# A change to a kernel

A Trainium2 kernel in raw Bass. Each change is traced through the code before it is run; then its result is given, and at the end why.

## The inputs

From the reference program:

~~~python
kernel_name = 'mk_xattn_seq_d1_seqx_r8_f6de38'
~~~

The reference program's inputs, by name, type and shape:

~~~text
x: float32 [32, 56, 512]
ctx_4096: float32 [32, 1500, 512]
mask_BxS2_ik0: int32 [32, 1500]
L0_xattn_Wq: float32 [512, 512]
L0_xattn_bq: float32 [512]
L0_xattn_Wk: float32 [512, 512]
L0_xattn_bk: float32 [512]
L0_xattn_Wv: float32 [512, 512]
L0_xattn_bv: float32 [512]
L0_xattn_Wo: float32 [512, 512]
L0_xattn_bo: float32 [512]
L0_xattn_ln_g: float32 [512]
L0_xattn_ln_b: float32 [512]
~~~

## The kernel

This version passes the check below. Parts that the changes do not touch are left out, as marked.

~~~python
from contextlib import ExitStack
import concourse.bass as bass
from concourse import mybir
F32 = mybir.dt.float32
F32R = mybir.dt.float32r
I32 = mybir.dt.int32
ALU = mybir.AluOpType
ACT = mybir.ActivationFunctionType
AX = mybir.AxisListType
P = 128
B, L, S, D = 32, 56, 1500, 512
NH, HD = 32, 16
KT = D // P
NG = 4
HG = NH // NG
SC = 125
NC_ = S // SC
NP = 6
SP_ = S // NP
NQ = 3
SQ = S // NQ
CQ = NC_ // NQ
NR = 3
NV = 3
DH = D // 2
HW = HG * L
HALF = HW // 2
VW = HD + 1
NQB = 4
BPB = B // NQB
ROWS = B * L
NT = ROWS // P
EPS = 1e-5
MASKED = -3.0e38
FLOOR = -1.0e38
MQ = HW // 4
def build_program(nc, ctxT, maskT, xT, x_rows, wqT, wkT, wvT, woT, bq, bk, bv_col, bo, ln_g,
                  ln_b, ident_in, head_mask_in, den_sel_in, q_scratch, att_scratch, out):
    with ExitStack() as ctx:
        def sb(name, shape, dt=F32):
            return ctx.enter_context(nc.sbuf_tensor(name + "_sb", shape, dt))
        def psum(name, shape):
            return ctx.enter_context(nc.psum_tensor(name, shape, F32))
        def sem(name):
            return ctx.enter_context(nc.semaphore(name))
        s_buf = sb("s_buf", [P, 2, NC_, HW])
        k_a = sb("k_a", [P, S], F32R)
        k_b = sb("k_b", [P, S], F32R)
        v_sb = sb("v_sb", [P, NC_, NH, VW])
        qd_hi = sb("qd_hi", [P, 2, 2, HALF], F32R)
        qd_lo = sb("qd_lo", [P, 2, 2, HALF], F32R)
        q_raw = sb("q_raw", [P, NG, 2, L])
        q_hi = sb("q_hi", [P, NG, 2, L], F32R)
        q_lo = sb("q_lo", [P, NG, 2, L])
        mx = sb("mx", [P, 2, HW])
        mx_one = sb("mx_one", [P, HW])
        col_max = sb("col_max", [MQ, 4])
        diag_hi = sb("diag_hi", [MQ, 4, MQ], F32R)
        diag_lo = sb("diag_lo", [MQ, 4, MQ], F32R)
        col_hi = sb("col_hi", [MQ, 4], F32R)
        col_lo = sb("col_lo", [MQ, 4])
        mask_i = sb("mask_i", [P, NC_], I32)
        mask_bias = sb("mask_bias", [P, NC_])
        o_raw = sb("o_raw", [P, 2 * L])
        o_rec = sb("o_rec", [P, 2 * L])
# ... lines 66 to 69 left out
        head_mask = sb("head_mask", [P, 4])
# ... lines 71 to 73 left out
        bk_sb = sb("bk_sb", [P, KT])
        bv_sb = sb("bv_sb", [P, NG, 2])
        with ExitStack() as projections:
            def sb_proj(name, shape, dt=F32):
                return projections.enter_context(nc.sbuf_tensor(name + "_sb", shape, dt))
# ... lines 79 to 85 left out
        wo_out = sb("wo_out", [P, KT, D])
        bo_out = sb("bo_out", [P, D])
        assert 4 * (KT + 1) * D <= 4 * NR * KT * SP_
        att = sb("att", [P, KT, ROWS])
# ... lines 90 to 100 left out
        wv_raw = stage[:, KT * D:2 * KT * D]
        wq_raw = stage[:, 2 * KT * D:3 * KT * D].rearrange("p (k n) -> p k n", k=KT)
        NX = BPB * L
        x_at = 3 * KT * D
        x_raw = stage[:, x_at:x_at + 2 * KT * NX].rearrange("p (s k n) -> p s k n", s=2, k=KT)
        q_stage = v_sb[:, :, :, :].rearrange("p c h w -> p (c h w)")[:, 0:4 * NX].rearrange(
            "p (s n) -> p s n", s=4)
        ps_k = psum("ps_k", [P, 512])
        ps_v = psum("ps_v", [P, 512])
        ps_score = [psum(f"ps_score{i}", [P, 512]) for i in range(4)]
        ps_o = psum("ps_o", [P, 512])
        ps_max = psum("ps_max", [P, 512])
        weights_loaded = sem("weights_loaded")
        wq_loaded = sem("wq_loaded")
        consts_loaded = sem("consts_loaded")
        x_loaded = [sem(f"x_loaded{i}") for i in range(2)]
# ... lines 117 to 122 left out
        q_stored = [sem(f"q_stored{i}") for i in range(4)]
        raw_loaded = [sem(f"raw_loaded{i}") for i in range(NR)]
        batch_loaded = sem("batch_loaded")
        c_hi_ready = sem("c_hi_ready")
        c_lo_ready = sem("c_lo_ready")
        q_hi_ready = sem("q_hi_ready")
# ... lines 129 to 132 left out
        k_hi_ready = sem("k_hi_ready")
        k_lo_ready = sem("k_lo_ready")
        vproj_done = sem("vproj_done")
        v_ready = sem("v_ready")
        scores_done = sem("scores_done")
        s_ready = sem("s_ready")
# ... lines 139 to 161 left out
        y_ready = sem("y_ready")
# ... lines 163 to 168 left out
        yg_ready = sem("yg_ready")
        yo_ready = sem("yo_ready")
        out_stored = sem("out_stored")
        NMAX = 6
        SH = 4
        NSH = NC_ // SH
        QDMA = 32
        BATCH_DMA = QDMA + 16
        NT_ATT = (0, 4, NT - 1, NT)
        assert (NT - 1) * P <= (B - 1) * L
        NB = 6
        EX = 8
        block = ctx.enter_context(nc.Block())
        @block.sync
        def _(sp):
            sp.dma_start(wq_raw, wqT.rearrange("p (k n) -> p k n", k=KT)).then_inc(wq_loaded, 16)
            sp.dma_start(x_raw[:, 0], xT[0]).then_inc(x_loaded[0], 16)
            for dst, src in ((ident[:, :], ident_in), (head_mask[:, :], head_mask_in),
                             (den_sel[:, :], den_sel_in), (bq_sb[:, :], bq), (bk_sb[:, :], bk),
                             (bv_sb[:, :, :], bv_col.rearrange("p (g s) -> p g s", g=NG))):
                sp.dma_start(dst, src).then_inc(consts_loaded, 16)
            sp.dma_start(x_raw[:, 1], xT[1]).then_inc(x_loaded[1], 16)
            sp.dma_start(wk_raw, wkT).then_inc(weights_loaded, 16)
            sp.dma_start(wv_raw, wvT).then_inc(weights_loaded, 16)
            def load_piece(b, i, first):
                if not (first and i < NR):
                    sp.wait_ge(c_hi_ready, b * NP + (i + 1 - NR))
                    sp.wait_ge(c_lo_ready, b * NP + (i + 1 - NR))
                sp.dma_start(raw[:, i % NR], ctxT[bass.ds(b, 1), i].rearrange(
                    "o p k n -> (o p) k n")).then_inc(raw_loaded[i % NR], 16)
            def load_queries(b, first):
                if not first:
                    sp.wait_ge(q_lo_ready, b)
                    sp.wait_ge(mask_ready, b)
                for half in range(2):
                    sp.dma_start(q_raw[64 * half:64 * half + 64], q_scratch[bass.ds(b, 1)].rearrange(
                        "o p g s l -> (o p) g s l")).then_inc(batch_loaded, 16)
                sp.dma_start(mask_i[0:SC, :], maskT[bass.ds(b, 1)].rearrange(
                    "o p c -> (o p) c")).then_inc(batch_loaded, 16)
            def store_attention(b):
                sp.wait_ge(o_ready, (b + 1) * NG)
                for j in range(4):
                    sp.dma_start(
                        att_scratch[:, j, :, bass.ds(b, 1)].rearrange("s d o l -> d s (o l)"),
                        o_out[32 * j:32 * j + HD].rearrange("p g s l -> p (g s) l"),
                    ).then_inc(att_stored, 16)
            for i in range(NR):
                load_piece(0, i, True)
            for n in range(NQB):
                for g in range(NG):
                    i = n * NG + g
                    sp.wait_ge(q_evicted, i + 1)
                    for s in range(2):
                        sp.dma_start(
                            q_scratch[n * BPB:(n + 1) * BPB, :, g, s].rearrange("b p l -> p b l"),
                            q_stage[64 * s:64 * s + 64, i % 4].rearrange("p (b l) -> p b l", b=BPB),
                        ).then_inc(q_stored[i % 4], 16)
                if n + 2 < NQB:
                    sp.wait_ge(qproj_done, (n + 1) * NG)
                    sp.dma_start(x_raw[:, n % 2], xT[n + 2]).then_inc(x_loaded[n % 2], 16)
                if n == 0:
                    for i in range(4):
                        sp.wait_ge(q_stored[i], 32)
                    load_queries(0, True)
                if n == 2:
                    for i in range(NR, NP):
                        load_piece(0, i, True)
            for i in range(4):
                sp.wait_ge(q_stored[i], 32 * NQB)
            for i in range(NP):
                if i == NR:
                    load_queries(1, False)
                load_piece(1, i, False)
            with sp.Fori(1, B - 1) as b:
                store_attention(b - 1)
# ... lines 244 to 249 left out
            sp.wait_ge(c_lo_ready, B * NP)
            sp.dma_start(wo_out[:, :, :], woT.rearrange("p (k n) -> p k n", k=KT)).then_inc(wo_loaded, 16)
            sp.dma_start(bo_out[:, :], bo.partition_broadcast(P)).then_inc(wo_loaded, 16)
            def load_att(i):
                rows = slice(NT_ATT[i] * P, NT_ATT[i + 1] * P)
                sp.dma_start(att[:, :, rows], att_scratch.rearrange(
                    "(k s) j d b l -> (s j d) k (b l)", k=KT)[:, :, rows]).then_inc(att_loaded[i], 16)
            def load_x(i):
                tiles = slice(i * (NT // 2), (i + 1) * (NT // 2))
                sp.dma_start(y[:, tiles], x_rows.rearrange("(i p) n -> p i n", p=P)[:, tiles]).then_inc(
                    x_in[i], 16)
            sp.wait_ge(kproj_done, B * NG * NQ)
            sp.wait_ge(vproj_done, B * NG * NV)
            sp.wait_ge(att_stored, 64 * (B - 1))
# ... lines 264 to 272 left out
            def store_tiles(n, count):
                sp.wait_ge(yo_ready, n + count)
                sp.dma_start(out[bass.ds(n * P, count * P)].rearrange("(i p) n -> p i n", p=P),
                             y[:, bass.ds(n, count)]).then_inc(out_stored, 16)
            with sp.Fori(0, NT // 2 - 1) as i:
                store_tiles(i * 2, 2)
# ... lines 279 to 282 left out
        def _(pe):
            pe.wait_ge(wq_loaded, 16)
            for n in range(NQB):
                pe.wait_ge(x_loaded[n % 2], 16 * (n // 2 + 1))
                for g in range(NG):
                    i = n * NG + g
                    if i >= 4:
                        pe.wait_ge(q_evicted, i - 3)
                    for k in range(KT):
                        mm = nc.tensor.matmul(ps_score[i % 4][:, 0:NX], wq_raw[:, k, g * P:(g + 1) * P],
                                              x_raw[:, n % 2, k], start=(k == 0), stop=(k == KT - 1))
                    mm.then_inc(qproj_done, 1)
            pe.wait_ge(consts_loaded, 96)
            pe.wait_ge(memsets_done, 3)
            pe.wait_ge(weights_split_hi, 2)
            pe.wait_ge(weights_split_lo, 2)
            def project_k(t, b, g, q, first, between=None):
# ... lines 300 to 302 left out
                if not (first and g == 0 and q == 0):
                    pe.wait_ge(k_lo_ready, t * NQ + q)
                bank = ps_k[:, 0:SQ]
                keys = slice(q * SQ, (q + 1) * SQ)
                cols = slice(g * P, (g + 1) * P)
                for k in range(KT):
# ... lines 309 to 312 left out
                    mm = nc.tensor.matmul(bank, wk_lo[:, k, cols], c_hi[:, k, keys], start=False,
                                          stop=(k == KT - 1))
                mm.then_inc(kproj_done, 1)
            def project_v(t, g, n, first):
                if not (first and g == 0 and n == 0):
                    pe.wait_ge(v_ready, t * NV + n)
                half = slice((g // 2) * DH, (g // 2 + 1) * DH)
                for c in range(2):
# ... lines 321 to 323 left out
                    for k in range(KT):
                        hi, lo = c_hi[:, k, keys], c_lo[:, k, keys]
                        nc.tensor.matmul(bank, hi, wv_hi[:, k, half], start=(k == 0), stop=False)
                        nc.tensor.matmul(bank, hi, wv_lo[:, k, half], start=False, stop=False)
                        mm = nc.tensor.matmul(bank, lo, wv_hi[:, k, half], start=False,
                                              stop=(k == KT - 1))
                mm.then_inc(vproj_done, 1)
            def scores(t, g, c, first):
                if c == 0:
                    pe.wait_ge(qd_ready, t + 1)
                if c % CQ == 0:
                    pe.wait_ge(k_hi_ready, 2 * (t * NQ + c // CQ + 1))
                    pe.wait_ge(k_lo_ready, t * NQ + c // CQ + 1)
                if not (first and g == 0 and c < 4):
                    pe.wait_ge(s_ready, t * NC_ + c - 3)
                bank = ps_score[c % 4]
                for s, kk in enumerate((k_a, k_b)):
                    w = kk[:, c * SC:(c + 1) * SC]
                    o = bank[0:SC, s * HALF:(s + 1) * HALF]
                    nc.tensor.matmul(o, w, qd_hi[:, g % 2, s], start=True, stop=False)
                    mm = nc.tensor.matmul(o, w, qd_lo[:, g % 2, s], start=False, stop=True)
                mm.then_inc(scores_done, 1)
            def max_transposes(t):
                pe.wait_ge(max_step, (t + 1) * NMAX)
                if not (isinstance(t, int) and t == 0):
                    pe.wait_ge(shifted, t * NSH)
                for i in range(4):
                    mm = nc.tensor.transpose(ps_max[0:MQ, i * SC:(i + 1) * SC],
                                             mx_one[0:SC, i * MQ:(i + 1) * MQ], ident[0:SC, 0:SC])
                mm.then_inc(maxT_done, 1)
            def max_spread(t):
                pe.wait_ge(diag_ready, t + 1)
                top = ps_max[0:SC, 0:HW]
                nc.tensor.matmul(top, ones[0:MQ, 0:SC], diag_hi[:, :, :].rearrange("p a n -> p (a n)"),
                                 start=True, stop=False)
                nc.tensor.matmul(top, ones[0:MQ, 0:SC], diag_lo[:, :, :].rearrange("p a n -> p (a n)"),
                                 start=False, stop=True).then_inc(spread_done, 1)
            def times_v(t, g, c):
                if c == 0:
# ... lines 363 to 377 left out
                if c == NC_ - 1:
                    mm.then_inc(pv_done, 1)
            def denominators(t):
                pe.wait_ge(o_raw_ready, t + 1)
                nc.tensor.matmul(ps_o[:, 2 * L:4 * L], den_sel[:, :], o_raw[:, :], start=True,
                                 stop=True, skip_group_check=True).then_inc(den_done, 1)
            def step(b, g, first):
                t = b * NG + g
                begun = not (first and g == 0)
                ended = not (first and g < 2)
                project_k(t, b, g, 0, first)
                if not (first and g < 3):
                    denominators(t - 3)
                project_v(t, g, 0, first)
                project_k(t, b, g, 1, first, between=t - 1 if begun else None)
                project_v(t, g, 1, first)
                if begun:
                    max_spread(t - 1)
                project_k(t, b, g, 2, first)
                project_v(t, g, 2, first)
                for c0 in range(0, NC_, SH):
                    for c in range(c0, c0 + SH):
                        if ended:
                            times_v(t - 2, (g - 2) % NG, c)
                    for c in range(c0, c0 + SH):
                        scores(t, g, c, first)
            for g in range(NG):
                step(0, g, True)
            with pe.Fori(1, B) as b:
                for g in range(NG):
                    step(b, g, False)
            def out_tile(n, bank):
                for k in range(KT):
                    mm = nc.tensor.matmul(bank[:, :], att[:, k, n * P:(n + 1) * P], wo_out[:, k],
                                          start=(k == 0), stop=(k == KT - 1))
                mm.then_inc(out_done, 1)
            banks = [ps_k, ps_v] + ps_score
            last = B * NG - 1
            pe.wait_ge(wo_loaded, 32)
            pe.wait_ge(att_loaded[0], 16)
            pe.wait_ge(k_lo_ready, B * NG * NQ)
            out_tile(0, banks[0])
            denominators(last - 2)
            for c in range(NC_):
                times_v(last - 1, NG - 2, c)
            max_transposes(last)
            denominators(last - 1)
            pe.wait_ge(v_ready, B * NG * NV)
            out_tile(1, banks[1])
            max_spread(last)
            pe.wait_ge(s_ready, B * NG * NC_)
            out_tile(2, banks[2])
            for c in range(NC_):
# ... lines 431 to 435 left out
            out_tile(5, banks[5])
            pe.wait_ge(y_ready, 1)
            out_tile(6, banks[0])
            pe.wait_ge(y_ready, 2)
            out_tile(7, banks[1])
            for n in range(NB + 2, NT - 2):
                pe.wait_ge(y_ready, n - 1)
                out_tile(n, banks[n % 2])
            pe.wait_ge(y_ready, NT - 3)
            out_tile(NT - 2, banks[0])
            pe.wait_ge(att_loaded[2], 16)
            pe.wait_ge(y_ready, NT - 2)
            out_tile(NT - 1, banks[1])
        @block.scalar
        def _(act):
            def split_hi(b, i, first):
                act.wait_ge(raw_loaded[i % NR], (b * 2 + i // NR + 1) * 16)
                if not first:
                    act.wait_ge(kproj_done, (b * NG - 1) * NQ + i // 2 + 1)
                    if i >= NV:
                        act.wait_ge(vproj_done, (b * NG - 1) * NV + i - NV + 1)
                nc.scalar.copy(c_hi[:, :, i * SP_:(i + 1) * SP_], raw[:, i % NR]).then_inc(c_hi_ready, 1)
            act.wait_ge(consts_loaded, 96)
            nc.scalar.mul(bq_scaled[:, :], bq_sb[:, :], HD ** -0.5).then_inc(bq_ready, 1)
            act.wait_ge(bq_ready, 1)
            for i in range(NQB * NG):
                if i == 4:
                    act.wait_ge(weights_loaded, 32)
                    nc.scalar.copy(wk_hi[:, :, :].rearrange("p k n -> p (k n)"), wk_raw).then_inc(weights_split_hi, 1)
                if i == 5:
                    nc.scalar.copy(wv_hi[:, :, :].rearrange("p k n -> p (k n)"), wv_raw).then_inc(weights_split_hi, 1)
                if i >= 6 and i % 2 == 0 and i < 12:
                    split_hi(0, (i - 6) // 2, True)
                act.wait_ge(qproj_done, i + 1)
                if i >= 4:
                    act.wait_ge(q_stored[i % 4], 32 * (i // 4))
                nc.scalar.activation(q_stage[:, i % 4], ps_score[i % 4][:, 0:NX], ACT.Identity,
                                     bias=bq_scaled[:, i % NG:i % NG + 1],
                                     scale=HD ** -0.5).then_inc(q_evicted, 1)
            def round_queries(b):
                act.wait_ge(batch_loaded, (b + 1) * BATCH_DMA)
                if not (isinstance(b, int) and b == 0):
                    act.wait_ge(qd_ready, b * NG)
                nc.scalar.copy(q_hi[:, :, :, :], q_raw[:, :, :, :]).then_inc(q_hi_ready, 1)
            def evict_k_hi(t, g, q, first):
                act.wait_ge(kproj_done, t * NQ + q + 1)
                if not (first and g == 0) and q == 0:
                    act.wait_ge(scores_done, t * NC_)
                cols = slice(q * SQ, (q + 1) * SQ)
                bank = ps_k
                nc.scalar.activation(k_a[0:64, cols], bank[0:64, 0:SQ], ACT.Identity,
                                     bias=bk_sb[0:64, g:g + 1]).then_inc(k_hi_ready, 1)
                nc.scalar.activation(k_b[64:128, cols], bank[64:128, 0:SQ], ACT.Identity,
                                     bias=bk_sb[64:128, g:g + 1]).then_inc(k_hi_ready, 1)
            def exps(t, g, i):
                act.wait_ge(shifted, t * NSH + i + 1)
                part = s_buf[0:SC, g % 2, i * SH:(i + 1) * SH]
                nc.scalar.activation(part, part, ACT.Exp).then_inc(exp_done, 1)
            def evict_v(t, g, n, first):
                act.wait_ge(vproj_done, t * NV + n + 1)
                if not first and g % 2 == 0 and n == 0:
                    act.wait_ge(pv_done, t - 2)
                c = (g % 2) * 2 * NV + 2 * n
                heads = slice((g // 2) * (NH // 2), (g // 2 + 1) * (NH // 2))
                nc.scalar.copy(v_sb[0:SC, c:c + 2, heads, 0:HD], ps_v[0:SC, :].rearrange(
                    "p (c h d) -> p c h d", c=2, d=HD)).then_inc(v_ready, 1)
            def evict_scores(t, b, g, c0, c1):
                if g == 0 and c0 == 0:
                    act.wait_ge(mask_ready, b + 1)
                for c in range(c0, c1):
                    act.wait_ge(scores_done, t * NC_ + c + 1)
                    nc.scalar.activation(s_buf[0:SC, g % 2, c], ps_score[c % 4][0:SC, 0:HW],
                                         ACT.Identity, bias=mask_bias[0:SC, c:c + 1]).then_inc(s_ready, 1)
            for i in range(NR, NP):
                split_hi(0, i, True)
            round_queries(0)
            def step(b, g, first, last):
                t = b * NG + g
                begun = not (first and g == 0)
                if g == 0 and not first:
                    split_hi(b, 4, False)
                    split_hi(b, 5, False)
                evict_k_hi(t, g, 0, first)
                evict_v(t, g, 0, first)
                if g == 3 and not last:
                    round_queries(b + 1)
                    split_hi(b + 1, 0, False)
                    split_hi(b + 1, 1, False)
                evict_k_hi(t, g, 1, first)
                evict_v(t, g, 1, first)
                if g == 3 and not last:
                    split_hi(b + 1, 2, False)
                if begun:
                    exps(t - 1, (g - 1) % NG, 0)
                evict_k_hi(t, g, 2, first)
                if g == 3 and not last:
                    split_hi(b + 1, 3, False)
                if begun:
                    exps(t - 1, (g - 1) % NG, 1)
                evict_v(t, g, 2, first)
                evict_scores(t, b, g, 0, EX)
                if begun:
                    exps(t - 1, (g - 1) % NG, 2)
                evict_scores(t, b, g, EX, NC_)
            act.wait_ge(weights_split_lo, 2)
            act.wait_ge(memsets_done, 3)
            for g in range(NG):
                step(0, g, True, False)
# ... lines 544 to 550 left out
            def root(n, s):
                act.wait_ge(mv_ready, n + 1)
                nc.scalar.activation(std[:, s:s + 1], mv[:, s, 1:2], ACT.Sqrt,
                                     bias=eps[:, :]).then_inc(std_ready, 1)
            def scale(n, s):
                act.wait_ge(nmean_ready, n + 1)
                row = y[:, bass.ds(n, 1)].rearrange("p a n -> p (a n)")
                nc.scalar.activation(row, row, ACT.Identity, bias=nmean[:, s:s + 1],
                                     scale=rstd[:, s:s + 1]).then_inc(yn_ready, 1)
            act.wait_ge(eps_set, 1)
            root(0, 0)
            with act.Fori(0, NT // 2 - 1) as i:
# ... lines 563 to 570 left out
        def _(dve):
            nc.vector.memset(ps_o[:, :], 0.0).then_inc(memsets_done, 1)
            nc.vector.memset(ones[:, :].bitcast(F32), 1.0).then_inc(memsets_done, 1)
            for hi, lo, w, n in ((wk_hi, wk_lo, wk_raw, 1), (wv_hi, wv_lo, wv_raw, 2)):
                dve.wait_ge(weights_split_hi, n)
                nc.vector.tensor_tensor(lo[:, :, :].rearrange("p k n -> p (k n)"), w,
                                        hi[:, :, :].rearrange("p k n -> p (k n)").bitcast(F32),
                                        ALU.subtract).then_inc(weights_split_lo, 1)
            for i in range(4):
                dve.wait_ge(q_stored[i], 32 * NQB)
            nc.vector.memset(v_sb[:, :, :, HD:VW], 1.0).then_inc(memsets_done, 1)
            def evict_k_lo(t, g, q):
                dve.wait_ge(k_hi_ready, 2 * (t * NQ + q) + 1)
                cols = slice(q * SQ, (q + 1) * SQ)
                bank = ps_k
                nc.vector.scalar_tensor_tensor(
                    out=k_a[64:128, cols], in0=bank[0:64, 0:SQ], scalar=bk_sb[0:64, g:g + 1],
                    in1=k_a[0:64, cols].bitcast(F32), op0=ALU.add, op1=ALU.subtract)
                dve.wait_ge(k_hi_ready, 2 * (t * NQ + q) + 2)
                nc.vector.scalar_tensor_tensor(
                    out=k_b[0:64, cols], in0=bank[64:128, 0:SQ], scalar=bk_sb[64:128, g:g + 1],
                    in1=k_b[64:128, cols].bitcast(F32), op0=ALU.add, op1=ALU.subtract).then_inc(k_lo_ready, 1)
            def chunk_max(t, g, first):
                part = s_buf[0:SC, g % 2]
                acc = mx[0:SC]
                for i in range(5):
                    if i == 4 and not (first and g < 2):
                        take_output(t - 2)
                    dve.wait_ge(s_ready, t * NC_ + 2 * i + 4)
                    if i:
                        dve.wait_ge(max_step, t * NMAX + i)
                    nc.vector.tensor_tensor(acc, part[:, 2 * i + 2:2 * i + 4], acc if i else part[:, 0:2],
                                            ALU.max).then_inc(max_step, 1)
            def last_max(t):
                acc = mx[0:SC]
                if not (isinstance(t, int) and t == 0):
                    dve.wait_ge(maxT_done, t)
                dve.wait_ge(max_step, t * NMAX + 5)
                nc.vector.scalar_tensor_tensor(out=mx_one[0:SC], in0=acc[:, 0], scalar=FLOOR, in1=acc[:, 1],
                                               op0=ALU.max, op1=ALU.max).then_inc(max_step, 1)
            def mask_to_bias(b):
                dve.wait_ge(batch_loaded, (b + 1) * BATCH_DMA)
                if not (isinstance(b, int) and b == 0):
                    dve.wait_ge(s_ready, b * NG * NC_)
                nc.vector.tensor_scalar(mask_bias[0:SC, :], mask_i[0:SC, :], 0, MASKED, ALU.is_equal,
                                        ALU.mult).then_inc(mask_ready, 1)
            def partition_max(t):
                dve.wait_ge(maxT_done, t + 1)
                nc.vector.tensor_reduce(col_max[:, :], ps_max[0:MQ, 0:4 * SC].rearrange(
                    "p (a n) -> p a n", a=4), AX.X, ALU.max).then_inc(colmax_ready, 1)
                dve.wait_ge(colmax_ready, t + 1)
                nc.vector.tensor_copy(col_hi[:, :], col_max[:, :]).then_inc(colhi_ready, 1)
                for dst, src in ((diag_hi, col_hi[:, :].bitcast(F32)), (diag_lo, col_lo[:, :])):
                    if dst is diag_hi:
                        dve.wait_ge(colhi_ready, t + 1)
                        nc.vector.tensor_tensor(col_lo[:, :], col_max[:, :], src,
                                                ALU.subtract).then_inc(collo_ready, 1)
                    else:
                        dve.wait_ge(collo_ready, t + 1)
# ... lines 630 to 633 left out
            def shift(t, g):
                dve.wait_ge(spread_done, t + 1)
                top = ps_max[0:SC, 0:HW].unsqueeze(1).to_broadcast([SC, SH, HW])
                for i in range(NSH):
                    part = s_buf[0:SC, g % 2, i * SH:(i + 1) * SH]
                    nc.vector.tensor_tensor(part, part, top, ALU.subtract).then_inc(shifted, 1)
            def take_output(t):
                dve.wait_ge(pv_done, t + 1)
                if not (isinstance(t, int) and t == 0):
                    dve.wait_ge(mul_ready, t)
                nc.vector.tensor_copy(o_raw[:, :], ps_o[:, 0:2 * L]).then_inc(o_raw_ready, 1)
            def normalise(t, g, b):
                dve.wait_ge(den_done, t + 1)
                nc.vector.reciprocal(o_rec[:, :], ps_o[:, 2 * L:4 * L]).then_inc(rec_ready, 1)
                dve.wait_ge(rec_ready, t + 1)
                nc.vector.tensor_tensor(o_mul[:, :], o_raw[:, :], o_rec[:, :], ALU.mult).then_inc(mul_ready, 1)
                dve.wait_ge(mul_ready, t + 1)
                if g == 0 and not (isinstance(b, int) and b == 0):
                    dve.wait_ge(att_stored, b * 64)
                nc.vector.tensor_tensor(
                    o_out[:, g], o_mul[:, :].rearrange("p (s l) -> p s l", s=2),
                    bv_sb[:, g].unsqueeze(2).to_broadcast([P, 2, L]), ALU.add).then_inc(o_ready, 1)
            def step(b, g, first, last):
                t = b * NG + g
                begun = not (first and g == 0)
                evict_k_lo(t, g, 0)
                if begun:
                    last_max(t - 1)
                if not (first and g < 3):
                    normalise(t - 3, (g - 3) % NG, b if g == 3 else b - 1)
                if begun:
                    partition_max(t - 1)
                evict_k_lo(t, g, 1)
                if begun:
                    shift(t - 1, (g - 1) % NG)
                evict_k_lo(t, g, 2)
                chunk_max(t, g, first)
                if g == 3 and not last:
                    mask_to_bias(b + 1)
# ... lines 673 to 678 left out
            for g in range(NG):
                step(B - 1, g, False, True)
            last = B * NG - 1
            normalise(last - 2, NG - 3, B - 1)
            last_max(last)
            partition_max(last)
            take_output(last - 1)
            shift(last, NG - 1)
            normalise(last - 1, NG - 2, B - 1)
            banks = [ps_k, ps_v] + ps_score
            def tile_sum(n, s, bank):
                row = y[:, bass.ds(n, 1)].rearrange("p a n -> p (a n)")
                dve.wait_ge(out_done, n + 1)
                dve.wait_ge(xb_ready, n + 1)
                nc.vector.tensor_tensor(row, bank[:, :], row, ALU.add).then_inc(y_ready, 1)
                dve.wait_ge(wo_loaded, 32)
                dve.wait_ge(y_ready, n + 1)
                nc.vector.bn_stats(stats[:, :], row).then_inc(stats_ready, 1)
                dve.wait_ge(wo_loaded, 32)
                dve.wait_ge(stats_ready, n + 1)
                nc.vector.bn_aggr(mv[:, s], stats[:, :]).then_inc(mv_ready, 1)
            def tile_scale(n, s):
                dve.wait_ge(std_ready, n + 1)
                nc.vector.reciprocal(rstd[:, s:s + 1], std[:, s:s + 1]).then_inc(rstd_ready, 1)
                dve.wait_ge(rstd_ready, n + 1)
                nc.vector.scalar_tensor_tensor(
                    out=nmean[:, s:s + 1], in0=mv[:, s, 0:1], scalar=-1.0, in1=rstd[:, s:s + 1],
                    op0=ALU.mult, op1=ALU.mult).then_inc(nmean_ready, 1)
            def tile_gain(n):
                row = y[:, bass.ds(n, 1)].rearrange("p a n -> p (a n)")
                dve.wait_ge(yn_ready, n + 1)
                nc.vector.tensor_tensor(row, row, g_out[:, :], ALU.mult).then_inc(yg_ready, 1)
            dve.wait_ge(vproj_done, B * NG * NV)
            nc.vector.memset(eps[:, :], EPS).then_inc(eps_set, 1)
            tile_sum(0, 0, banks[0])
            tile_sum(1, 1, banks[1])
# ... lines 715 to 735 left out
        def _(pool):
            def split_lo(b, i):
                pool.wait_ge(c_hi_ready, b * NP + i + 1)
                keys = slice(i * SP_, (i + 1) * SP_)
                nc.gpsimd.tensor_tensor(c_lo[:, :, keys], raw[:, i % NR], c_hi[:, :, keys].bitcast(F32),
                                        ALU.subtract).then_inc(c_lo_ready, 1)
            def split_queries(b):
                pool.wait_ge(q_hi_ready, b + 1)
                nc.gpsimd.tensor_tensor(q_lo[:, :, :, :], q_raw[:, :, :, :], q_hi[:, :, :, :].bitcast(F32),
                                        ALU.subtract).then_inc(q_lo_ready, 1)
            def query_blocks(t, b, g, first):
                if not (first and g < 2):
                    pool.wait_ge(scores_done, (t - 1) * NC_)
                pool.wait_ge(q_lo_ready, b + 1)
                for dst, src in ((qd_hi, q_hi), (qd_lo, q_lo)):
                    for s in range(2):
                        q = src[:, g, s] if src is q_lo else src[:, g, s].bitcast(F32)
                        last = nc.gpsimd.tensor_tensor(
                            dst[:, g % 2, s].rearrange("p (h l) -> p h l", h=4),
                            q.unsqueeze(1).to_broadcast([P, 4, L]),
                            head_mask[:, :].unsqueeze(2).to_broadcast([P, 4, L]), ALU.mult)
                last.then_inc(qd_ready, 1)
            pool.wait_ge(consts_loaded, 96)
            for i in range(NP):
                split_lo(0, i)
            split_queries(0)
            query_blocks(0, 0, 0, True)
            def step(b, g, first, last):
                t = b * NG + g
                if g == 0 and not first:
                    split_lo(b, 4)
                    split_lo(b, 5)
                if g < 3:
                    query_blocks(t + 1, b, g + 1, first)
                elif not last:
                    split_queries(b + 1)
                    query_blocks(t + 1, b + 1, 0, False)
                    for i in range(4):
                        split_lo(b + 1, i)
# ... lines 775 to 781 left out
            def add_bo(i):
                pair = y[:, bass.ds(i * 2, 2)]
                nc.gpsimd.tensor_tensor(pair, pair, bo_out[:, :].unsqueeze(1).to_broadcast([P, 2, D]),
                                        ALU.add).then_inc(xb_ready, 2)
            def add_ln_b(n):
                row = y[:, bass.ds(n, 1)].rearrange("p a n -> p (a n)")
                pool.wait_ge(yg_ready, n + 1)
                nc.gpsimd.tensor_tensor(row, row, b_out[:, :], ALU.add).then_inc(yo_ready, 1)
            pool.wait_ge(wo_loaded, 32)
            pool.wait_ge(x_in[0], 16)
# ... lines 792 to 799 left out
def kernel(x, ctx_4096, mask_BxS2_ik0, L0_xattn_Wq, L0_xattn_bq, L0_xattn_Wk, L0_xattn_bk,
# ... lines 801 to 804 left out
    def c(a):
        return np.ascontiguousarray(a)
    def weight(w):
        return c(np.asarray(w).T.reshape(KT, P, D).transpose(1, 0, 2).reshape(P, KT * D))
    def column(v):
        return c(np.asarray(v).reshape(KT, P).T)
    x = np.asarray(x)
    context = np.asarray(ctx_4096)
    rows = np.arange(P)
    head_mask = ((rows[:, None] % 64) // HD == np.arange(4)[None, :]).astype(np.float32)
# ... lines 815 to 818 left out
    arrays = {
# ... lines 820 to 826 left out
        "bo": c(L0_xattn_bo), "ln_g": c(L0_xattn_ln_g), "ln_b": c(L0_xattn_ln_b),
        "ident": np.eye(P, dtype=np.float32), "head_mask": head_mask, "den_sel": den_sel,
    }
    nc = bacc.Bacc("TRN2", target_bir_lowering=False, num_devices=1)
    ap = {n: nc.dram_tensor(n, a.shape, mybir.dt.from_np(a.dtype), kind="ExternalInput").ap()
          for n, a in arrays.items()}
    q_scratch = nc.dram_tensor("q_scratch", (B, 64, NG, 2, L), F32, kind="Internal").ap()
    att_scratch = nc.dram_tensor("att_scratch", (NG * 2, 4, HD, B, L), F32, kind="Internal").ap()
    out = nc.dram_tensor("out", (ROWS, D), F32, kind="ExternalOutput").ap()
    build_program(nc, ap["ctxT"], ap["maskT"], ap["xT"], ap["x_rows"], ap["wqT"], ap["wkT"],
                  ap["wvT"], ap["woT"], ap["bq"], ap["bk"], ap["bv_col"], ap["bo"], ap["ln_g"],
                  ap["ln_b"], ap["ident"], ap["head_mask"], ap["den_sel"], q_scratch, att_scratch, out)
    r = run_bass_kernel_spmd(nc, [arrays], core_ids=[0])
    return r.results[0]["out"].reshape(B, L, D)
~~~

## The check

Each version is built for the chip and then run in the instruction-level simulator with its race detector on. The run must end, and the outputs must be finite and agree with the reference within bounds. A version can fail by a data race, a semaphore race, a deadlock, NaN or inf, wrong values, a read of memory that it has not written, or a refusal by the build. The simulator fills memory that was never written with NaN and refuses most reads of bytes that still belong to an earlier tile. The race detector takes semaphore waits and drains, with what follows from them, as order. Queue order serves between TensorE's matmuls and transposes, except in the row-tile case below; on another engine it does not order a compute instruction's write after an earlier compute instruction's read, whatever the distance. It also counts as data races, when nothing orders them, two engines on one PSUM bank and 32-partition quadrant, reads included; two matmuls from different row tiles of one tiling mode into one bank and quadrant; and two Pool instructions in which different Q7 cores both read or both write the same 16 partitions, the cores being counted from each operand's start partition. A wait on an engine's compute instruction covers its earlier compute instructions. Most reads of SBUF or PSUM bytes last written under another tensor's name are refused, padding included.

## Change 1, to the kernel above

~~~diff
--- before.py
+++ after.py
@@ -44,14 +44,14 @@
         def sem(name):
             return ctx.enter_context(nc.semaphore(name))
         s_buf = sb("s_buf", [P, 2, NC_, HW])
-        k_a = sb("k_a", [P, S], F32R)
-        k_b = sb("k_b", [P, S], F32R)
+        k_hi = sb("k_hi", [P, S], F32R)
+        k_lo = sb("k_lo", [P, S], F32R)
         v_sb = sb("v_sb", [P, NC_, NH, VW])
-        qd_hi = sb("qd_hi", [P, 2, 2, HALF], F32R)
-        qd_lo = sb("qd_lo", [P, 2, 2, HALF], F32R)
-        q_raw = sb("q_raw", [P, NG, 2, L])
-        q_hi = sb("q_hi", [P, NG, 2, L], F32R)
-        q_lo = sb("q_lo", [P, NG, 2, L])
+        qd_hi = sb("qd_hi", [P, 2, HALF], F32R)
+        qd_lo = sb("qd_lo", [P, 2, HALF], F32R)
+        q_raw = sb("q_raw", [P, NG, L])
+        q_hi = sb("q_hi", [P, NG, L], F32R)
+        q_lo = sb("q_lo", [P, NG, L])
         mx = sb("mx", [P, 2, HW])
         mx_one = sb("mx_one", [P, HW])
         col_max = sb("col_max", [MQ, 4])
@@ -107,7 +107,7 @@
             "p (s n) -> p s n", s=4)
         ps_k = psum("ps_k", [P, 512])
         ps_v = psum("ps_v", [P, 512])
-        ps_score = [psum(f"ps_score{i}", [P, 512]) for i in range(4)]
+        ps_score = [psum(f"ps_score{i}", [P, 2, 512]) for i in range(2)]
         ps_o = psum("ps_o", [P, 512])
         ps_max = psum("ps_max", [P, 512])
         weights_loaded = sem("weights_loaded")
@@ -172,8 +172,7 @@
         NMAX = 6
         SH = 4
         NSH = NC_ // SH
-        QDMA = 32
-        BATCH_DMA = QDMA + 16
+        BATCH_DMA = 32
         NT_ATT = (0, 4, NT - 1, NT)
         assert (NT - 1) * P <= (B - 1) * L
         NB = 6
@@ -200,9 +199,8 @@
                 if not first:
                     sp.wait_ge(q_lo_ready, b)
                     sp.wait_ge(mask_ready, b)
-                for half in range(2):
-                    sp.dma_start(q_raw[64 * half:64 * half + 64], q_scratch[bass.ds(b, 1)].rearrange(
-                        "o p g s l -> (o p) g s l")).then_inc(batch_loaded, 16)
+                sp.dma_start(q_raw[:, :, :], q_scratch[bass.ds(b, 1)].rearrange(
+                    "o p g l -> (o p) g l")).then_inc(batch_loaded, 16)
                 sp.dma_start(mask_i[0:SC, :], maskT[bass.ds(b, 1)].rearrange(
                     "o p c -> (o p) c")).then_inc(batch_loaded, 16)
             def store_attention(b):
@@ -218,23 +216,21 @@
                 for g in range(NG):
                     i = n * NG + g
                     sp.wait_ge(q_evicted, i + 1)
-                    for s in range(2):
-                        sp.dma_start(
-                            q_scratch[n * BPB:(n + 1) * BPB, :, g, s].rearrange("b p l -> p b l"),
-                            q_stage[64 * s:64 * s + 64, i % 4].rearrange("p (b l) -> p b l", b=BPB),
-                        ).then_inc(q_stored[i % 4], 16)
+                    sp.dma_start(q_scratch[n * BPB:(n + 1) * BPB, :, g].rearrange("b p l -> p b l"),
+                                 q_stage[:, i % 4].rearrange("p (b l) -> p b l", b=BPB),
+                                 ).then_inc(q_stored[i % 4], 16)
                 if n + 2 < NQB:
                     sp.wait_ge(qproj_done, (n + 1) * NG)
                     sp.dma_start(x_raw[:, n % 2], xT[n + 2]).then_inc(x_loaded[n % 2], 16)
                 if n == 0:
                     for i in range(4):
-                        sp.wait_ge(q_stored[i], 32)
+                        sp.wait_ge(q_stored[i], 16)
                     load_queries(0, True)
                 if n == 2:
                     for i in range(NR, NP):
                         load_piece(0, i, True)
             for i in range(4):
-                sp.wait_ge(q_stored[i], 32 * NQB)
+                sp.wait_ge(q_stored[i], 16 * NQB)
             for i in range(NP):
                 if i == NR:
                     load_queries(1, False)
@@ -289,7 +285,7 @@
                     if i >= 4:
                         pe.wait_ge(q_evicted, i - 3)
                     for k in range(KT):
-                        mm = nc.tensor.matmul(ps_score[i % 4][:, 0:NX], wq_raw[:, k, g * P:(g + 1) * P],
+                        mm = nc.tensor.matmul(ps_score[i % 4 // 2][:, i % 2, 0:NX], wq_raw[:, k, g * P:(g + 1) * P],
                                               x_raw[:, n % 2, k], start=(k == 0), stop=(k == KT - 1))
                     mm.then_inc(qproj_done, 1)
             pe.wait_ge(consts_loaded, 96)
@@ -332,16 +328,16 @@
                 if c == 0:
                     pe.wait_ge(qd_ready, t + 1)
                 if c % CQ == 0:
-                    pe.wait_ge(k_hi_ready, 2 * (t * NQ + c // CQ + 1))
                     pe.wait_ge(k_lo_ready, t * NQ + c // CQ + 1)
-                if not (first and g == 0 and c < 4):
-                    pe.wait_ge(s_ready, t * NC_ + c - 3)
-                bank = ps_score[c % 4]
-                for s, kk in enumerate((k_a, k_b)):
-                    w = kk[:, c * SC:(c + 1) * SC]
-                    o = bank[0:SC, s * HALF:(s + 1) * HALF]
-                    nc.tensor.matmul(o, w, qd_hi[:, g % 2, s], start=True, stop=False)
-                    mm = nc.tensor.matmul(o, w, qd_lo[:, g % 2, s], start=False, stop=True)
+                if c % 2 == 0 and not (first and g == 0 and c < 4):
+                    pe.wait_ge(s_ready, t * NC_ + c - 2)
+                keys = slice(c * SC, (c + 1) * SC)
+                for n, (kk, qd) in enumerate(((k_hi, qd_hi), (k_hi, qd_lo), (k_lo, qd_hi))):
+                    for s in range(2):
+                        rows = slice(64 * s, 64 * s + 64)
+                        mm = nc.tensor.matmul(
+                            ps_score[c // 2 % 2][0:SC, s, c % 2 * HALF:(c % 2 + 1) * HALF],
+                            kk[rows, keys], qd[rows, g % 2], start=(n == 0), stop=(n == 2))
                 mm.then_inc(scores_done, 1)
             def max_transposes(t):
                 pe.wait_ge(max_step, (t + 1) * NMAX)
@@ -408,10 +404,10 @@
                     step(b, g, False)
             def out_tile(n, bank):
                 for k in range(KT):
-                    mm = nc.tensor.matmul(bank[:, :], att[:, k, n * P:(n + 1) * P], wo_out[:, k],
+                    mm = nc.tensor.matmul(bank, att[:, k, n * P:(n + 1) * P], wo_out[:, k],
                                           start=(k == 0), stop=(k == KT - 1))
                 mm.then_inc(out_done, 1)
-            banks = [ps_k, ps_v] + ps_score
+            banks = [ps_k[:, :], ps_v[:, :]] + [ps_score[i][:, j] for i in range(2) for j in range(2)]
             last = B * NG - 1
             pe.wait_ge(wo_loaded, 32)
             pe.wait_ge(att_loaded[0], 16)
@@ -468,25 +464,22 @@
                     split_hi(0, (i - 6) // 2, True)
                 act.wait_ge(qproj_done, i + 1)
                 if i >= 4:
-                    act.wait_ge(q_stored[i % 4], 32 * (i // 4))
-                nc.scalar.activation(q_stage[:, i % 4], ps_score[i % 4][:, 0:NX], ACT.Identity,
+                    act.wait_ge(q_stored[i % 4], 16 * (i // 4))
+                nc.scalar.activation(q_stage[:, i % 4], ps_score[i % 4 // 2][:, i % 2, 0:NX], ACT.Identity,
                                      bias=bq_scaled[:, i % NG:i % NG + 1],
                                      scale=HD ** -0.5).then_inc(q_evicted, 1)
             def round_queries(b):
                 act.wait_ge(batch_loaded, (b + 1) * BATCH_DMA)
                 if not (isinstance(b, int) and b == 0):
                     act.wait_ge(qd_ready, b * NG)
-                nc.scalar.copy(q_hi[:, :, :, :], q_raw[:, :, :, :]).then_inc(q_hi_ready, 1)
+                nc.scalar.copy(q_hi[:, :, :], q_raw[:, :, :]).then_inc(q_hi_ready, 1)
             def evict_k_hi(t, g, q, first):
                 act.wait_ge(kproj_done, t * NQ + q + 1)
                 if not (first and g == 0) and q == 0:
                     act.wait_ge(scores_done, t * NC_)
                 cols = slice(q * SQ, (q + 1) * SQ)
-                bank = ps_k
-                nc.scalar.activation(k_a[0:64, cols], bank[0:64, 0:SQ], ACT.Identity,
-                                     bias=bk_sb[0:64, g:g + 1]).then_inc(k_hi_ready, 1)
-                nc.scalar.activation(k_b[64:128, cols], bank[64:128, 0:SQ], ACT.Identity,
-                                     bias=bk_sb[64:128, g:g + 1]).then_inc(k_hi_ready, 1)
+                nc.scalar.activation(k_hi[:, cols], ps_k[:, 0:SQ], ACT.Identity,
+                                     bias=bk_sb[:, g:g + 1]).then_inc(k_hi_ready, 1)
             def exps(t, g, i):
                 act.wait_ge(shifted, t * NSH + i + 1)
                 part = s_buf[0:SC, g % 2, i * SH:(i + 1) * SH]
@@ -504,7 +497,8 @@
                     act.wait_ge(mask_ready, b + 1)
                 for c in range(c0, c1):
                     act.wait_ge(scores_done, t * NC_ + c + 1)
-                    nc.scalar.activation(s_buf[0:SC, g % 2, c], ps_score[c % 4][0:SC, 0:HW],
+                    nc.scalar.activation(s_buf[0:SC, g % 2, c].rearrange("p (s n) -> p s n", s=2),
+                                         ps_score[c // 2 % 2][0:SC, :, c % 2 * HALF:(c % 2 + 1) * HALF],
                                          ACT.Identity, bias=mask_bias[0:SC, c:c + 1]).then_inc(s_ready, 1)
             for i in range(NR, NP):
                 split_hi(0, i, True)
@@ -577,19 +571,14 @@
                                         hi[:, :, :].rearrange("p k n -> p (k n)").bitcast(F32),
                                         ALU.subtract).then_inc(weights_split_lo, 1)
             for i in range(4):
-                dve.wait_ge(q_stored[i], 32 * NQB)
+                dve.wait_ge(q_stored[i], 16 * NQB)
             nc.vector.memset(v_sb[:, :, :, HD:VW], 1.0).then_inc(memsets_done, 1)
             def evict_k_lo(t, g, q):
-                dve.wait_ge(k_hi_ready, 2 * (t * NQ + q) + 1)
+                dve.wait_ge(k_hi_ready, t * NQ + q + 1)
                 cols = slice(q * SQ, (q + 1) * SQ)
-                bank = ps_k
                 nc.vector.scalar_tensor_tensor(
-                    out=k_a[64:128, cols], in0=bank[0:64, 0:SQ], scalar=bk_sb[0:64, g:g + 1],
-                    in1=k_a[0:64, cols].bitcast(F32), op0=ALU.add, op1=ALU.subtract)
-                dve.wait_ge(k_hi_ready, 2 * (t * NQ + q) + 2)
-                nc.vector.scalar_tensor_tensor(
-                    out=k_b[0:64, cols], in0=bank[64:128, 0:SQ], scalar=bk_sb[64:128, g:g + 1],
-                    in1=k_b[64:128, cols].bitcast(F32), op0=ALU.add, op1=ALU.subtract).then_inc(k_lo_ready, 1)
+                    out=k_lo[:, cols], in0=ps_k[:, 0:SQ], scalar=bk_sb[:, g:g + 1],
+                    in1=k_hi[:, cols].bitcast(F32), op0=ALU.add, op1=ALU.subtract).then_inc(k_lo_ready, 1)
             def chunk_max(t, g, first):
                 part = s_buf[0:SC, g % 2]
                 acc = mx[0:SC]
@@ -685,12 +674,12 @@
             take_output(last - 1)
             shift(last, NG - 1)
             normalise(last - 1, NG - 2, B - 1)
-            banks = [ps_k, ps_v] + ps_score
+            banks = [ps_k[:, :], ps_v[:, :]] + [ps_score[i][:, j] for i in range(2) for j in range(2)]
             def tile_sum(n, s, bank):
                 row = y[:, bass.ds(n, 1)].rearrange("p a n -> p (a n)")
                 dve.wait_ge(out_done, n + 1)
                 dve.wait_ge(xb_ready, n + 1)
-                nc.vector.tensor_tensor(row, bank[:, :], row, ALU.add).then_inc(y_ready, 1)
+                nc.vector.tensor_tensor(row, bank, row, ALU.add).then_inc(y_ready, 1)
                 dve.wait_ge(wo_loaded, 32)
                 dve.wait_ge(y_ready, n + 1)
                 nc.vector.bn_stats(stats[:, :], row).then_inc(stats_ready, 1)
@@ -741,19 +730,18 @@
                                         ALU.subtract).then_inc(c_lo_ready, 1)
             def split_queries(b):
                 pool.wait_ge(q_hi_ready, b + 1)
-                nc.gpsimd.tensor_tensor(q_lo[:, :, :, :], q_raw[:, :, :, :], q_hi[:, :, :, :].bitcast(F32),
+                nc.gpsimd.tensor_tensor(q_lo[:, :, :], q_raw[:, :, :], q_hi[:, :, :].bitcast(F32),
                                         ALU.subtract).then_inc(q_lo_ready, 1)
             def query_blocks(t, b, g, first):
                 if not (first and g < 2):
                     pool.wait_ge(scores_done, (t - 1) * NC_)
                 pool.wait_ge(q_lo_ready, b + 1)
                 for dst, src in ((qd_hi, q_hi), (qd_lo, q_lo)):
-                    for s in range(2):
-                        q = src[:, g, s] if src is q_lo else src[:, g, s].bitcast(F32)
-                        last = nc.gpsimd.tensor_tensor(
-                            dst[:, g % 2, s].rearrange("p (h l) -> p h l", h=4),
-                            q.unsqueeze(1).to_broadcast([P, 4, L]),
-                            head_mask[:, :].unsqueeze(2).to_broadcast([P, 4, L]), ALU.mult)
+                    q = src[:, g] if src is q_lo else src[:, g].bitcast(F32)
+                    last = nc.gpsimd.tensor_tensor(
+                        dst[:, g % 2].rearrange("p (h l) -> p h l", h=4),
+                        q.unsqueeze(1).to_broadcast([P, 4, L]),
+                        head_mask[:, :].unsqueeze(2).to_broadcast([P, 4, L]), ALU.mult)
                 last.then_inc(qd_ready, 1)
             pool.wait_ge(consts_loaded, 96)
             for i in range(NP):
@@ -830,7 +818,7 @@
     nc = bacc.Bacc("TRN2", target_bir_lowering=False, num_devices=1)
     ap = {n: nc.dram_tensor(n, a.shape, mybir.dt.from_np(a.dtype), kind="ExternalInput").ap()
           for n, a in arrays.items()}
-    q_scratch = nc.dram_tensor("q_scratch", (B, 64, NG, 2, L), F32, kind="Internal").ap()
+    q_scratch = nc.dram_tensor("q_scratch", (B, P, NG, L), F32, kind="Internal").ap()
     att_scratch = nc.dram_tensor("att_scratch", (NG * 2, 4, HD, B, L), F32, kind="Internal").ap()
     out = nc.dram_tensor("out", (ROWS, D), F32, kind="ExternalOutput").ap()
     build_program(nc, ap["ctxT"], ap["maskT"], ap["xT"], ap["x_rows"], ap["wqT"], ap["wkT"],
~~~

### Trace

1. Diff in order.
   - `k_a`/`k_b` become `k_hi`/`k_lo`; `qd_*`, `q_raw`, `q_hi` and `q_lo` lose the `2` dimension.
   - `ps_score`: four one-bank tensors become two tensors `[P, 2, 512]`.
   - `BATCH_DMA` goes from 48 to 32; `load_queries` has one query DMA instead of two.
   - Query store: one DMA of 128 partitions; `q_stored` waits go from 32 to 16 per trip.
   - Query projection and its eviction: the bank is indexed `[i % 4 // 2][:, i % 2]`.
   - `scores`: the `k_hi_ready` wait is dropped, the `s_ready` wait runs only on even `c`, and six 64-row matmuls go to `[c // 2 % 2][0:SC, s, c % 2 half]`.
   - `out_tile`, `banks` and `tile_sum` take access patterns.
   - `round_queries`, `evict_k_hi`, `evict_scores`, `evict_k_lo`, `split_queries` and `query_blocks` follow the new shapes.
   - `q_scratch` becomes `(B, P, NG, L)`.

2. Space and operands. Each removed `2` dimension shrinks SBUF use. PSUM: `ps_k`, `ps_v`, `ps_o` and `ps_max` hold one bank each, and the two score tensors hold 2 x 2 KiB each, for 8 banks. HALF = 448/2 = 224, so a matmul output is 224 fp32 at column 0 or 224, ending at 448 of 512 inside one bank. The partition slices `64 * s` start at 0 and 64. Both `kk[rows, keys]` and `qd[rows, g % 2]` use the same rows. No illegal operand shows.

3. DMA counts. `load_queries` issues one query DMA and one mask DMA, 32 per batch; the waits `(b + 1) * BATCH_DMA` are 32, 64, and finally 1024. The store adds 16 to `q_stored[i % 4]` per trip; ACT's wait at i = 4 is 16, at i = 15 is 48, and the closing wait is 64. SP waits on all four at 16 before `load_queries(0, True)`, so `q_scratch` batch 0 is written for every `g`. The removed half loop took its increments and its doubled thresholds with it.

4. K eviction. ACT writes `k_hi` on all 128 rows with one increment; DVE waits `t * NQ + q + 1`, giving 1, 2, 3 in the first step. DVE then reads `ps_k` and writes `k_lo`. PE and DVE stay ordered on `ps_k` by `pe.wait_ge(k_lo_ready, t * NQ + q)`; project_k is partly left out, so its other lines are not judged. Question: does dropping `k_hi_ready` from `scores` expose `k_hi`? PE waits `k_lo_ready >= t * NQ + c // CQ + 1`; that DVE instruction waited for the matching `k_hi_ready`. The order follows transitively, so this closes. Overwriting for the next step is held by `act.wait_ge(scores_done, t * NC_)` at q = 0.

5. Arithmetic. The old stacked operand formed hi and lo of K against q_hi and q_lo. The new one forms hi·hi, hi·lo and lo·hi, dropping only lo·lo, a product of two rounding residues. `head_mask` uses `(rows % 64) // HD`, so each 64-row half masks its own four heads. Eviction puts half `s` at columns `s * 224` of `s_buf`, as before. Host array construction in kernel is partly left out. Values look preserved.

6. Row tiles. Rows 0–63 and 64–127 are different row tiles. The output index `s` is the bank within the tensor: s = 0 goes to the first bank and s = 1 to the second. The Trainium skill's tensor-engine page lets different row groups run concurrently, and its PSUM page forbids two row tiles in one bank; here the tile and bank follow each other, so the TensorE pair closes. For `start=(n == 0)`: c and c + 1 share a bank, and the start of c + 1 clears c's bits, but c's last matmul has already been issued in that bank, and the clear leaves data alone. No sum is lost.

7. Slot reuse. At c = 2 of t = 0 there is no wait, since c < 4. At c = 4 the wait is `s_ready >= 2`: evictions of c = 0 and 1 are done, which are the previous users of tensor 0. At c = 10: `s_ready >= 8` covers c = 6 and 7, the previous users of tensor 1. In a later step, c = 0 waits `t * 12 - 2`, covering chunks 8 and 9 of the previous step in tensor 0; c = 2 waits `t * 12`, covering 10 and 11. Reuse of the tensor from four chunks earlier is held.

8. Question: what of two chunks inside one pair? For t = 0, c = 0 writes both banks of `ps_score[0]`, columns 0–223, and ends with `scores_done` = 1. Then c = 1: `c % CQ` is 1 with CQ = 4, `c % 2` is 1, so PE meets no wait at all and writes both banks of `ps_score[0]`, columns 224–447. Meanwhile ACT's `act.wait_ge(scores_done, t * NC_ + c + 1)` passes at 1, and its activation reads `ps_score[0][0:SC, :, 0:224]`, partitions 0–124 of those same two banks. PE's c = 1 matmuls do not wait for that read, and the read does not wait for `scores_done` = 2.

9. Does anything else order them? `s_ready` is the increment of that read, and PE next waits on it at c = 4, after c = 1. `times_v` is issued before the four scores of the group, not between them. The ACT wait for c = 1 comes after ACT's c = 0 read. So nothing orders the pair. The columns are disjoint, but the skill's PSUM page says that two engines on one bank and quadrant collide whatever the columns, and that such accesses must be guarded by bank. The former `ps_score[c % 4]` put c = 0 and c = 1 in different banks.

10. Middle trip: t = 5, c = 6: ACT passes at `scores_done` = 67 and reads tensor 1 while PE issues c = 7 into tensor 1 without a wait. The last pair, c = 10 and 11, is the same. Each even chunk in every step has this exposure.

11. Remaining places. The query projection keeps one bank per `i % 4`, with `q_evicted` at i - 3 guarding reuse. `banks` has six single-bank patterns in the same order on PE and DVE. `query_blocks` writes the whole of `dst[:, g % 2]` in one instruction for each of hi and lo, with the increment on the last and `scores_done` guarding reuse. These close.

12. Forecast: no earlier refusal, count fault or wrong value was found. The first fault met is at t = 0, c = 0 and 1: ACT's read and PE's write share PSUM banks and quadrants with no order, a bank conflict present on any schedule by lack of a wait. It counts as a data race.

Verdict before the run: it fails with a data race (chance of passing: 4 in 100).

### Result

The version failed with a data race.

~~~text
PsumBankConflict: PSUM bank conflict (core 0): Activation READ(ps_score0) and the earlier PE WRITE(ps_score0) both use PSUM bank 2, partitions 0-31, and nothing orders them: the earlier instruction is PE instruction #183 and engine Activation is only synchronized with PE instructions through #178.
Prior Instruction I-515 :  PE Matmult out=[dt.float32@ps_score0_set+224:[[1024, 125], [1, 224]]] in=[dt.float32r@qd_hi_sb_set:[[448, 64], [1, 224]], dt.float32r@k_lo_sb_set+125:[[1500, 64], [1, 125]]] start_tensor_calc=False stop_tensor_calc=True tile_size=(64, 128) tile_position=(0, 0) 
Current Instruction I-3144 : ACT Activation wait:S[scores_done]>=1 out=[dt.float32@s_buf_sb_set:[[10752, 125], [1, 448]]] in=[dt.float32@ps_score0_set:[[1024, 125], [512, 2], [1, 224]], dt.float32@mask_bias_sb_set:[[12, 125], [1, 1]], 1, 0] func=ActivationFunctionType.Identity  update:S[s_ready]++1
~~~

## Trying a fix

Steps 8 and 9 found this. PE instruction #183 is chunk 1's k_lo matmul of half 0 at column 224 of ps_score0; Activation I-3144 reads chunk 0 on scores_done >= 1, synchronized through #178, chunk 0's last matmul. Eviction must wait for the whole pair.

~~~diff
--- before.py
+++ after.py
@@ -497,5 +497,5 @@
                     act.wait_ge(mask_ready, b + 1)
                 for c in range(c0, c1):
-                    act.wait_ge(scores_done, t * NC_ + c + 1)
+                    act.wait_ge(scores_done, t * NC_ + c // 2 * 2 + 2)
                     nc.scalar.activation(s_buf[0:SC, g % 2, c].rearrange("p (s n) -> p s n", s=2),
                                          ps_score[c // 2 % 2][0:SC, :, c % 2 * HALF:(c % 2 + 1) * HALF],
~~~

Both chunks of a pair now finish before ACT reads either, and the existing s_ready wait keeps the next pair in that tensor behind both reads. The odd chunk meets no PE wait, and the ranges 0 to 8 and 8 to 12 split no pair, so no cycle of waits appears. The remaining risk is a second fault in the row tiling, the dropped product or left-out lines; the printed parts show none. Chance of passing: 91 in 100.

The patched version passed the check.

The run confirms that ACT's reads of a pair now follow both chunks' matmuls, and that the row tiling, counts and values pass the check; the patched version was not run on a chip. The patch cures the fault. It gives up only the eviction of an even chunk while PE works on its odd partner; PE can still fill the other score tensor.

## Why change 1 failed

The deciding rule is that two engines need an order on one PSUM bank and 32-partition quadrant, reads included, even for disjoint columns. It stands in the check and on the Trainium skill's PSUM page. Before the change, `ps_score[c % 4]` gave c and c + 1 separate banks, so a wait for chunk c alone was enough.

That page says that the chip raises PSUM_COLLISION and that colliding reads return mostly wrong data, so a chip would be harmed whenever the accesses overlap (not run).

The trace in hindsight. The forecast was right, and steps 8 and 9 decided it. Recounted and holding: c = 6 at t = 5 waits for 67, c = 10 waits for `s_ready` >= 8, and `CQ` = 4, so c = 1 skips the `k_lo_ready` wait. Step 5 leans on host arrays that are partly left out, and step 4 leaves unseen lines of `project_k` unjudged. The patched version, which differs from the failing one in the `scores_done` wait of `evict_scores` alone, passed. In the simulator that settles the doubts over dropped lo·lo, row tiles, DMA counts and `k_hi_ready`.

To carry over. When two chunks are packed into one PSUM bank at different columns, check that waits order the read by another engine against every matmul into that bank and quadrant, not only against those that write its own columns. Either the reader waits for the matmul or the matmul waits for the read.
